# A change to a kernel

A Trainium2 kernel in raw Bass. Each change is traced through the code before it is run; then its result is given, and at the end why.

## The inputs

From the reference program:

~~~python
kernel_name = 'mk_decoder_postln_d1_seqx_r4_18b121'
~~~

The reference program's inputs, by name, type and shape:

~~~text
x: float32 [8, 112, 256]
ctx_1024: float32 [8, 375, 256]
mask_Bx1x1xS2_ff0: float32 [8, 1, 1, 375]
L0_attn_W1: float32 [256, 256]
L0_attn_b1: float32 [256]
L0_attn_W2: float32 [256, 256]
L0_attn_b2: float32 [256]
L0_attn_W3: float32 [256, 256]
L0_attn_b3: float32 [256]
L0_attn_W4: float32 [256, 256]
L0_attn_b4: float32 [256]
L0_xattn_cq_w: float32 [256, 256]
L0_xattn_cq_b: float32 [256]
L0_xattn_ck_w: float32 [256, 256]
L0_xattn_ck_b: float32 [256]
L0_xattn_cv_w: float32 [256, 256]
L0_xattn_cv_b: float32 [256]
L0_xattn_co_w: float32 [256, 256]
L0_xattn_co_b: float32 [256]
L0_xattn_co_g: float32 [256]
L0_xattn_co_be: float32 [256]
L0_xattn_sq_w: float32 [256, 256]
L0_xattn_sq_b: float32 [256]
L0_xattn_sk_w: float32 [256, 256]
L0_xattn_sk_b: float32 [256]
L0_xattn_sv_w: float32 [256, 256]
L0_xattn_sv_b: float32 [256]
L0_xattn_so_w: float32 [256, 256]
L0_xattn_so_b: float32 [256]
L0_xattn_so_g: float32 [256]
L0_xattn_so_be: float32 [256]
L0_xattn_fi_w: float32 [256, 1024]
L0_xattn_fi_b: float32 [1024]
L0_xattn_fo_w: float32 [1024, 256]
L0_xattn_fo_b: float32 [256]
L0_xattn_fo_g: float32 [256]
L0_xattn_fo_be: float32 [256]
L0_ffn_centroids: float32 [8, 256]
L0_ffn_gamma: float32 [8, 256]
L0_ffn_beta: float32 [8, 256]
L0_ffn_W1: float32 [8, 1024, 256]
L0_ffn_b1: float32 [8, 1024]
L0_ffn_W2: float32 [8, 256, 1024]
L0_ffn_b2: float32 [8, 256]
~~~

## The kernel

This version passes the check below. Parts that the changes do not touch are left out, as marked.

~~~python
import numpy as np
import concourse.bass as bass
from concourse import mybir
from contextlib import ExitStack
F32 = mybir.dt.float32
I32 = mybir.dt.int32
U32 = mybir.dt.uint32
ALU = mybir.AluOpType
ACT = mybir.ActivationFunctionType
AX = mybir.AxisListType
B, S, D, KX = 8, 112, 256, 375
H, HD = 16, 16
F, E = 1024, 8
C = D // 128
FC = F // 128
BLOCK = 128
BLOCKS = B * S // BLOCK
FEED = [(0, 1), (2, 3), (4, 5), (6,)]
KEPT_BLOCKS = 3
KP, KC = 125, 3
HG = 4
NG = H // HG
GROUPS = B * NG
HB = 128 // HD
VW = 3 * D // 2
SUB = 32
SUBS = 128 // SUB
PARTS = (B * S - 128) // SUB
MIXED = PARTS // SUBS
TILES = E + MIXED
MIXED_AT = 7
EXPERT_AT = [t if t < MIXED_AT else t - 1 for t in range(E + 1)]
PW = 3 * D + F
XW = D + 4
ALPHA, TOKEN, DEV, RSTD = range(D, XW)
NR = 6
BANKS = 8
EPS = 1e-5
FAR = 4096.0
RT = 4
PIECES = [FC * len(blocks) * BLOCK // 512 for blocks in FEED]
FIRST_PIECE = [sum(PIECES[:q]) for q in range(len(FEED) + 1)]
SELF_AT = 384
EXP_AT = KC * S
COLS = dict(b1=0, b2=2, b3=4, cqb=6, ckb=8, cvb=10, sqb=12, skb=14, svb=16, fib=18, cog=26, cobe=28,
            sog=30, sobe=32, gamma=34, beta=50, moeb1=66, cent=130)
NCOLS = 146
ROWS = ["b4", "cob", "cog", "cobe", "sob", "sog", "sobe", "fob", "fog", "fobe"]
WEIGHTS = ["W1", "W2", "W3", "W4", "cq", "ck", "cv", "co", "sq", "sk", "sv", "so"]
LAG = 8
LATE = 2
EARLY = 2
WARM = 4
WARM_FIRST = 6
ORDER = (
    "aqk*2 as aw as at av ck av ck ay at ab aqk ax cv ay cq ck av as qk ab cm qk at cm*3 aqk sh cv ax qk cm ay ck cm cq tk as ex cv*2 ab ex "
    "tk ex qk cm av cm ex cv qk av cm*2 cv sh ax at qk tk ex cm ex tk qk cm ex*2 cm*2 pv*2 qk as cm cq aqk at cy ay ck cb ck cm cv cx sh as "
    "ay tk ex tk ex sh sqk ex*2 av tk ex qk cm ex cm pv tk ex*2 as ck ab qk cm at cm pv qk ax sv sh cm cv ck cm cv cy tk ab cb ex qk cm cv*2 "
# ... lines 59 to 67 left out
def aqk_of(u):
    return u if u < 2 else u - u % 2
def batches_of_aqk(u):
    return [u] if u < 2 else [u, u + 1]
def steps():
    order, count = [], {}
    for word in ORDER.split():
        stage, _, times = word.partition("*")
        for _ in range(int(times or 1)):
            i = count.get(stage, 0)
            order.append((stage, i))
            count[stage] = i + (len(batches_of_aqk(i)) if stage == "aqk" else 1)
    for early, later in ((("sc", BLOCKS - LATE - 1), ("room", 0)), (("room", 0), ("sc", BLOCKS - LATE)), (("en", 0), ("ei", 0)), (("ei", 0), ("first", 0)), (("f2", 4), ("en", 1)), (("ei", 1), ("first", FC)), (("rk", BLOCKS - 1), ("tot", 0)),
                         (("f1", FIRST_PIECE[-1] - 1), ("ei", 0)), (("ex", 2 * (GROUPS + LAG) - 1), ("ei", 0))):
        assert order.index(early) < order.index(later), (early, later)
    return order
HALVES = C * B + LAG // 2
SETUP = 18
SETUP_DVE = 14
EARLY_PIECES = FIRST_PIECE[1 + next(q for q, blocks in enumerate(FEED) if BLOCKS - LATE - 1 in blocks)]
STEPS = steps()
def number(increments):
    count, before = 0, {}
    for stage in STEPS:
        if stage[0] in increments:
            before[stage] = count
            count += increments[stage[0]]
    return before, count
OUT_STAGES = dict(aw=4, aqk=2, av=1, ay=1, ax=1, ck=1, cv=1, cq=1, pv=1, cy=1, cx=1, sqk=2, sv=1, sy=1, sx=1, f2=1, sc=1, rk=1, room=1,
                  sh=1, f1=1, zx=1)
OUT_STAGES["as"], OUT_STAGES["at"] = 1, 1
OUT, N_OUT = number(OUT_STAGES)
BY_ACT = ("as", "at", "av", "ax", "ck", "cx", "sx", "zx", "f1")
SLOTS = [(n + k, stage[0] in BY_ACT) for stage, n in OUT.items() for k in range(OUT_STAGES[stage[0]])]
ACT_READS = {n: i for i, n in enumerate(n for n, by_act in SLOTS if by_act)}
DVE_READS = {n: i for i, n in enumerate(n for n, by_act in SLOTS if not by_act)}
VISIT, _ = number({"qk": 1, "tk": 1})
VISITED = list(VISIT)
MAXED, _ = number({"cm": 1})
EXPED, N_EXPED = number({"ex": 1})
LAST_BANKS = (4, 6, 7)
TILE_STAGES = ("wm", "ei", "first", "tot")
# ... lines 110 to 113 left out
    def age(b):
        return free_at[b]
# ... lines 116 to 134 left out
SLOT_BANK, SLOT_AFTER, VISIT_BANKS, VISIT_AFTER, TILE_AFTER = deal_banks()
OPENED, N_NORM = number(dict(ay=1, cy=1, sy=1, f2=1, zf=1))
FINISHED, _ = number(dict(ab=1, cb=1, sb=1, zf=1, zb=1))
FINISHES = dict(ay="ab", cy="cb", sy="sb", f2="zf", zf="zb")
RESID, _ = number({"as": 1, "ab": 1, "cb": 1})
MOVES = [[(u, u * (BLOCK - S), S, 0)] * (u < BLOCKS) + [(u - 1, 0, u * (BLOCK - S), BLOCK - u * (BLOCK - S))] * (u > 0) for u in range(B)]
MADE, _ = number({"sb": 1})
KEPT, _ = number({"cq": 1})
def decoder_layer(nc, xT, xrow, ctxT, mask, weights, fi, fo, cols, rows, vb, b2rows, expert_rows, moe, x_slots, x_more, out):
    ctx = ExitStack()
    with ctx:
        def sb(name, shape, dt=F32):
            return ctx.enter_context(nc.sbuf_tensor(name, shape, dt))
        def sem(name):
            return ctx.enter_context(nc.semaphore(name))
        MOE_WORDS = E * 2 * C * F
        ARENA = 48898
        arena = sb("arena", [128, ARENA])
        top = [0]
        def take(words):
            top[0] += words
            assert top[0] <= ARENA, top
            return arena[:, top[0] - words:top[0]]
        def ring(words, shape, n=2):
            names, sizes = shape
            return take(n * words).rearrange(f"p (r {' '.join(names)}) -> p r {' '.join(names)}", r=n, **dict(zip(names, sizes)))
# ... lines 161 to 198 left out
        fi_end = top[0]
        resid = take(B * D).rearrange("p (u d) -> p u d", u=B)
        ybuf = take(NR * D).rearrange("p (r d) -> p r d", r=NR)
        x3T = take(C * B * S).rearrange("p (c n) -> p c n", c=C)
        x5T = ring(C * BLOCK, (("c", "s"), (C, BLOCK)))
        hiddenT = take(FC * KEPT_BLOCKS * BLOCK).rearrange("p (f n) -> p f n", f=FC)
        zero = arena[:, top[0] - 2 * XW:top[0]].rearrange("p (r w) -> p r w", r=2)
        pairs = hiddenT.rearrange("p f n -> p (f n)")[:, 0:8 * C * S]
        QTa, KTa = [pairs[:, t * 4 * C * S:(t + 1) * 4 * C * S].rearrange("p (r c s) -> p r c s", r=2, c=C) for t in range(2)]
        assert 8 * C * S + 2 * XW <= FC * KEPT_BLOCKS * BLOCK
        moved_rows = take(2 * D).rearrange("p (r d) -> p r d", r=2)
        fo_at = top[0]
        fo_sb = take(FC * D).rearrange("p (f d) -> p f d", f=FC)
        spread = take(len(ROWS) * D).rearrange("p (r d) -> p r d", r=len(ROWS))
        R = {name: spread[0:128 if name in ("sog", "sobe", "fob", "fog") else S, i] for i, name in enumerate(ROWS)}
        row_bias = {"c": v_bias[:, 0], "s": v_bias[:, 1]}
        W = {name: (wA, wC, wS)[i // 4][:, i % 4] for i, name in enumerate(WEIGHTS)}
# ... lines 216 to 221 left out
        assert XW + D <= (BLOCKS - LATE) * BLOCK
        def at_late(words, at):
            assert MOE_WORDS + at + words <= ARENA
            return arena[:, MOE_WORDS + at:MOE_WORDS + at + words]
        xsT = at_late(2 * C * 128, 0).rearrange("p (r c s) -> p r c s", r=2, c=C)
        hidT = at_late(2 * F, 512).rearrange("p (r f s) -> p r f s", r=2, f=FC)
        xs = at_late(4 * XW, 2560).rearrange("p (r d) -> p r d", r=4)
        early_x, early_xn = [xs_early, xs[:, 1]], [xsn_early, at_late(D, 2048)]
        xsn = at_late(2 * D, 3600).rearrange("p (r d) -> p r d", r=2)
        yrow = at_late(2 * D, 4112).rearrange("p (r d) -> p r d", r=2)
        ys = at_late(2 * D, 4624).rearrange("p (r d) -> p r d", r=2)
        params = at_late(3 * PW, 6080).rearrange("p (r w) -> p r w", r=3)
        b2_sb = at_late(E * D, 11520).rearrange("p (e d) -> p e d", e=E)
        hid_rows = at_late(F, 13568)
        part_ge = at_late(PARTS * (E - 1), 14592).rearrange("p (k e) -> p k e", k=PARTS)
        part_expert = at_late(PARTS, 14760)
        over = at_late(E * PARTS, 14784).rearrange("p (e k) -> p e k", e=E)
        slot_ge = at_late(MIXED * (E - 1), 14976).rearrange("p (m e) -> p m e", m=MIXED)
        assert 3 * PW <= 11520 - 6080 and fi_end == MOE_WORDS + 2048 and fo_at == MOE_WORDS + 11520
        xrows = sb("xrows", [128, B, XW])
# ... lines 242 to 254 left out
        meanvar = sb("meanvar", [128, NR, 2])
        vareps = sb("vareps", [128, NR, 1])
        rstd = sb("rstd", [128, NR, 1])
# ... lines 258 to 279 left out
        token_slot2 = sb("token_slot2", [128, B], U32)
# ... lines 281 to 283 left out
        base = sb("base", [128, E])
# ... lines 285 to 292 left out
        psum = ctx.enter_context(nc.psum_tensor("banks", [128, BANKS * 512], F32))
# ... lines 294 to 296 left out
        def col(name, i=0, p=128):
            return consts[0:p, COLS[name] + i:COLS[name] + i + 1]
        w_first, w_second, w_third, w_cross, w_out, w_self, w_ffn = [sem(n) for n in "w_first w_second w_third w_cross w_out w_self w_ffn".split()]
        consts_in, b4_in, cob_in, rows_in, v_bias_in, x_first_in, x_second_in, x_early_in, x_late_in, xrow_first_in, xrow_second_in, xrow_in, v_bias_late_in, w_query, zero_in, moe_b2_in = [sem(n) for n in (
            "consts_in", "b4_in", "cob_in", "rows_in", "v_bias_in", "x_first_in", "x_second_in", "x_early_in", "x_late_in", "xrow_first_in", "xrow_second_in", "xrow_in", "v_bias_late_in", "w_query", "zero_in", "moe_b2_in")]
# ... lines 302 to 314 left out
            "e_chain p_chain x5_varied x5_rstd best_ready best_scaled exped alphaed picked placed scattered totals more_placed "
            "more_scattered moe_in0 t_normed t_xT_full t_xT_ready t_gained t_rows_full t_rows_ready t_hid_full t_hid_ready "
            "t_y_full t_based t_y_added t_stats t_rstd t_y_ready "
            "early_in early_normed counted").split()]
        moe_in = [moe_in0] + [sem(f"moe_in{e}") for e in range(1, E)]
        x1_moved, rows_moved = [[sem(f"{name}_moved{u}") for u in range(B)] for name in ("x1", "rows")]
        y_sent = (sem("y_sent0"), sem("y_sent1"))
        tile_in = [sem(f"tile_in{i}") for i in range(4)]
        params_in = [sem(f"params_in{i}") for i in range(3)]
        part_in = [sem(f"part_in{k}") for k in range(SUBS)]
        block = ctx.enter_context(nc.Block())
        def first_wait(engine):
            waited = {}
            def after(sem, count):
                if waited.get(sem, 0) >= count:
                    return
                waited[sem] = count
                engine.wait_ge(sem, count)
            return after
        def out_slot_read(n):
            return (act_read, ACT_READS[n] + 1) if n in ACT_READS else (dve_read, DVE_READS[n] + 1)
        def out_read(stage, i, k=0):
            return out_slot_read(OUT[stage, i] + k)
        def bank_read(reader):
            if reader[0] == "slot":
                return out_slot_read(reader[1])
            stage, i = VISITED[reader[1]]
            half = reader[2]
            return (negmax_ready, MAXED["cm", 2 * i + half] + 1) if stage == "qk" else (probs_ready, EXPED["ex", 2 * i + half] + 1)
        def half_scores(v, half):
            b = VISIT_BANKS[v][half]
            return banks[:, b:b + 2]
        def heads_at(i):
            m, u = i % C, max(0, (i - LAG // 2) // C)
            at = cross_heads_at + m * S
            step = self_heads_at + m * B * S + u * S - at
            assert S <= step and at + 2 * step <= ARENA
            return arena[:, at:at + 2 * step].rearrange("p (k x) -> p k x", k=2)[:, :, 0:S]
        def kinds_of(i):
            return range(0 if i < GROUPS else 1, 2 if i >= LAG else 1)
        def pieces(i):
            q = next(q for q in range(len(FEED)) if i < FIRST_PIECE[q + 1])
            blocks, per = FEED[q], FC // PIECES[q]
            return q, blocks, range((i - FIRST_PIECE[q]) * per, (i - FIRST_PIECE[q] + 1) * per)
        def batches_moved(engine, sems, j):
            for u in (j, j + 1):
                engine.wait_ge(sems[u], 16 * len(MOVES[u]))
        def halves(i):
            return [(kind, h) for kind, h in ((0, i), (1, i - LAG // 2)) if 0 <= h < C * B]
        def group(n):
            u, g = divmod(n, NG)
            return u, g, g // 2, g % 2
        def mixed(t):
            return 0 if t == MIXED_AT else t - E if t > E else None
        def tile_rows(t):
            src, n = (x_slots, EXPERT_AT[t]) if mixed(t) is None else (x_more, mixed(t))
            return src[n * 128:(n + 1) * 128, :]
        def parts_used(engine):
            engine.wait_ge(more_placed, 3)
            return engine.value_load(parts_total[0:1, 0:1], min_val=0, max_val=PARTS)
        def when_used(engine, used, t):
            return engine.If(used > SUBS * (t - E))
        @block.sync
        def _(sp):
            def move_x1(u):
                sp.wait_ge(x1_biased, KEPT["cq", u] + 1)
                for j, lo, hi, at in MOVES[u]:
                    sp.dma_start(x1[at:at + hi - lo, j], moved_x1[lo:hi, u % 2]).then_inc(x1_moved[u], 16)
            def move_rows(u):
                sp.wait_ge(resid_ready, RESID["cb", u] + 1)
                for j, lo, hi, at in MOVES[u]:
                    sp.dma_start(resid[at:at + hi - lo, j], moved_rows[lo:hi, u % 2]).then_inc(rows_moved[u], 16)
            def place_mask(u):
                sp.wait_ge(*out_read("ck", C * u + C - 1))
                for p in range(2):
                    sp.dma_start(keysT[HD * (1 - p) + 1:128:2 * HD, u % 2, :, p], mask[u:u + 1].unsqueeze(1).to_broadcast([HG, C, KX]))\
                        .then_inc(mask_in[u % 2], 16)
            def load_expert(e):
                sp.dma_start(moe_w[:, e], moe[e]).then_inc(moe_in[e], 16)
# ... lines 394 to 417 left out
            for u in range(2, B):
# ... lines 419 to 423 left out
                move_x1(u - 1)
                if u >= 3:
                    move_rows(u - 3)
                if u == 2:
                    sp.wait_ge(setup, SETUP)
                    for t in range(TILES):
                        sp.dma_start(tile_rows(t), zero[:, t % 2]).then_inc(zero_in, 16)
                if 3 <= u < 5:
                    sp.dma_start(fi_sb[:, u - 3], fi[:, u - 3]).then_inc(w_ffn, 16)
                if 5 <= u < 7:
                    half = slice((u - 5) * FC // 2, (u - 4) * FC // 2)
                    sp.dma_start(fo_sb[:, half], fo[:, half]).then_inc(w_ffn, 16)
                if u == B - 2:
# ... lines 437 to 447 left out
            load_expert(4)
            sp.wait_ge(*out_read("sy", BLOCKS - 1))
            sp.wait_ge(x1_moved[B - 1], 16 * len(MOVES[B - 1]))
            load_expert(5)
            load_expert(6)
            sp.wait_ge(scattered, 16 * (BLOCKS - LATE))
            sp.wait_ge(*out_read("f1", EARLY_PIECES - 1))
            sp.dma_start(xs_early, x_slots[0:128, :]).then_inc(early_in, 16)
            sp.wait_ge(*out_read("f2", 4))
            sp.dma_start(xs[:, 1], tile_rows(1)).then_inc(tile_in[1], 16)
            sp.wait_ge(out_full, OUT["f2", BLOCKS - 1] + 1)
            sp.dma_start(b2_sb.rearrange("p e d -> p (e d)"), b2rows.to_broadcast([128, E * D])).then_inc(moe_b2_in, 16)
            sp.wait_ge(dve_read, len(DVE_READS))
            sp.wait_ge(act_read, len(ACT_READS))
            sp.wait_ge(scattered, 16 * BLOCKS)
            def load_tile(t):
                if t == MIXED_AT:
                    sp.wait_ge(more_scattered, 16 * BLOCKS)
                if t > 4:
                    sp.wait_ge(t_stats, t - 3)
                sp.dma_start(xs[:, t % 4], tile_rows(t)).then_inc(tile_in[t % 4], 16)
            for t in range(EARLY, E + 1):
                load_tile(t)
                if t == 4:
                    load_expert(7)
            used = parts_used(sp)
            with ExitStack() as further:
                for t in range(E + 1, TILES):
                    further.enter_context(when_used(sp, used, t))
                    load_tile(t)
            for t in (E - 1, E):
                sp.wait_ge(y_sent[t % 2], 16 * (t // 2 + 1))
        @block.tensor
        def _(pe):
            pe_after = first_wait(pe)
            mm = nc.tensor.matmul
            def out_slot(n):
                if SLOT_AFTER[n] is not None:
                    pe_after(*bank_read(SLOT_AFTER[n]))
                return bank[SLOT_BANK[n]]
            def score_strips(v):
                for reader in VISIT_AFTER[v]:
                    if reader is not None:
                        pe_after(*bank_read(reader))
                return [bank[b + k] for b in VISIT_BANKS[v] for k in range(2)]
            def tile_banks():
                for reader in TILE_AFTER:
                    pe_after(*bank_read(reader))
            def project_T(slot, w, src):
                dst = out_slot(slot)
                for m in range(C):
                    for k in range(C):
                        last = mm(dst[:, m * S:(m + 1) * S], w[:, k, m * 128:(m + 1) * 128], src[:, k], start=k == 0, stop=k == C - 1)
                last.then_inc(out_full, 1)
            def project_keys(slot, m, src):
                dst = out_slot(slot)
                for k in range(C):
                    last = mm(dst[:, 0:KX], W["ck"][:, k, m * 128:(m + 1) * 128], src[:, k], start=k == 0, stop=k == C - 1)
                last.then_inc(out_full, 1)
            def project_rows(slot, src, w, rows=S):
                dst = out_slot(slot)
                for k in range(C):
                    last = mm(dst[0:rows, 0:D], src[:, k], w[:, k], start=k == 0, stop=k == C - 1)
                last.then_inc(out_full, 1)
            def transposed_rows(dst, src, n, full):
                for m in range(C):
                    last = nc.tensor.transpose(dst[:, m * n:(m + 1) * n], src[:, m * 128:(m + 1) * 128], ident[0:n, 0:n])
                last.then_inc(full, 1)
            def first_layer(t, chunks_of=range(FC)):
                w1 = moe_w[:, EXPERT_AT[t], 0:C * F].rearrange("p (c f) -> p c f", c=C)
                for f in chunks_of:
                    for c in range(C):
                        last = mm(bank[2 * (t % 2) + f // 4][:, f % 4 * 128:(f % 4 + 1) * 128],
                                  w1[:, c, f * 128:(f + 1) * 128], xsT[:, t % 2, c], start=c == 0, stop=c == C - 1)
                    if f % 4 == 3:
                        last.then_inc(t_hid_full, 1)
            def second_layer(t):
                w2 = moe_w[:, EXPERT_AT[t], C * F:].rearrange("p (f d) -> p f d", f=FC)
                for f in range(FC):
                    if f % 4 == 0:
                        pe.wait_ge(t_hid_ready, 2 * t + f // 4 + 1)
                    last = mm(bank[6 + t % 2][:, 0:D], hidT[:, t % 2, f], w2[:, f], start=f == 0, stop=f == FC - 1)
                last.then_inc(t_y_full, 1)
            def tile_transposed(j):
                pe.wait_ge(t_normed, j + 1)
                if j >= 2:
                    pe.wait_ge(t_xT_ready, j - 1)
                for c in range(C):
                    last = nc.tensor.transpose(bank[4 + j % 2][:, c * 128:(c + 1) * 128],
                                               xsn[:, j % 2, c * 128:(c + 1) * 128], ident[:, :])
                last.then_inc(t_xT_full, 1)
# ... lines 539 to 762 left out
            def hidden_of_rows(t, half):
                pe.wait_ge(t_rows_ready, 2 * mixed(t) + half + 1)
                for f in range(4):
                    last = nc.tensor.transpose(bank[2 * (t % 2) + half][:, f * 128:(f + 1) * 128],
                                               hid_rows[:, (4 * half + f) * 128:(4 * half + f + 1) * 128], ident[:, :])
                last.then_inc(t_hid_full, 1)
# ... lines 769 to 819 left out
        def _(dve):
# ... lines 821 to 823 left out
            def link(ins):
                chain[0] += 1
                ins.then_inc(dve_chain, 1)
            def linked():
                dve.wait_ge(dve_chain, chain[0])
# ... lines 829 to 848 left out
            def full(n):
                dve_after(out_full, n + 1)
                return bank[SLOT_BANK[n]]
            def been_used(stage, i):
                if i >= 0:
                    dve_after(out_full, OUT[stage, i] + 1)
            def heads_of(dst, src, bias):
                def pairs(rows):
                    return rows.rearrange("p (a h d) -> p a h d", h=2, d=HD)
                return v.tensor_tensor(dst.rearrange("p (a x d) -> p a x d", x=3, d=HD)[:, :, 0::2], pairs(src), pairs(bias), ALU.add)
            def add_bias(dst, src, bias):
                return v.tensor_tensor(dst, src[:, 0:C * S].rearrange("p (c s) -> p c s", c=C),
                                       consts[:, COLS[bias]:COLS[bias] + C].unsqueeze(2).to_broadcast([128, C, S]), ALU.add)
# ... lines 862 to 874 left out
            def take_stats(k, n):
                v.bn_stats(stats[0:n, k % NR], ybuf[0:n, k % NR]).then_inc(dve_chain, 1)
                chain[0] += 1
                linked()
                v.bn_aggr(meanvar[0:n, k % NR], stats[0:n, k % NR]).then_inc(stats_ready, 1)
            for stage, i in STEPS:
# ... lines 881 to 975 left out
                elif stage == "f2":
                    k = open_norm(stage, i)
                    src = full(slot)
                    dve_after(rows_made, MADE["sb", i] + 1)
                    v.tensor_tensor(ybuf[:, k % NR], src[:, 0:D], resid[:, i], ALU.add).then_inc(dve_read, 1)
                    dve_after(*out_slot_read(slot))
                    take_stats(k, BLOCK)
# ... lines 983 to 1022 left out
                elif stage == "sc":
# ... lines 1024 to 1033 left out
                    linked()
                    v.tensor_scalar(onehot[:, i], marked[:, :], first[:, i:i + 1], None, ALU.is_equal).then_inc(picked, 1)
                    dve_after(picked, i + 1)
                    if i == BLOCKS - LATE - 1:
# ... lines 1038 to 1044 left out
                    dve_after(rstd_ready, k + 1)
                    v.tensor_scalar(best[:, i:i + 1], best[:, i:i + 1], rstd[:, k % NR], 0.5, ALU.mult, ALU.mult).then_inc(best_scaled, 1)
                elif stage == "al":
                    dve_after(exped, i + 1)
                    v.tensor_scalar(xrows[:, i, ALPHA:ALPHA + 1], ex[:, i:i + 1], 0.25, 0.25, ALU.mult, ALU.add).then_inc(alphaed, 1)
                elif stage == "rk":
                    src = full(slot)
# ... lines 1052 to 1058 left out
                    linked()
                    v.tensor_scalar(token_slot[:, i:i + 1], slotf[:, i:i + 1], spare[:, 0, i:i + 1], None, ALU.min).then_inc(placed, 1)
                elif stage == "room":
                    v.tensor_scalar(room[0:1], full(slot)[0:1, 0:EARLY], -1.0, 128.0, ALU.mult, ALU.add).then_inc(dve_read, 1)
# ... lines 1063 to 1073 left out
            def place_rest():
                ec = [0]
                def elink(ins):
                    ec[0] += 1
                    ins.then_inc(e_chain, 1)
                    dve.wait_ge(e_chain, ec[0])
                dve.wait_ge(totals, 1)
                v.tensor_tensor(over[:, :, :], total_of.unsqueeze(2).to_broadcast([128, E, PARTS]),
                                thr[:, :].unsqueeze(1).to_broadcast([128, E, PARTS]), ALU.is_gt)\
                    .then_inc(more_placed, 1)
                dve.wait_ge(more_placed, 1)
                elink(v.reduce_sum(nmore[:, :], over[:, :, :], axis=AX.X))
                elink(v.tensor_copy(ends[:, 0:1], nmore[:, 0:1]))
# ... lines 1087 to 1095 left out
                elink(v.tensor_tensor(slotf[:, n], slotf[:, n], past[:, n], ALU.max))
                v.tensor_tensor(token_slot2[:, n], slotf[:, n], spare[:, 1, n], ALU.min).then_inc(more_placed, 1)
            def name_parts():
                ec = [0]
                def elink(ins):
                    ec[0] += 1
                    ins.then_inc(p_chain, 1)
                    dve.wait_ge(p_chain, ec[0])
# ... lines 1104 to 1111 left out
                v.tensor_copy(slot_expert[:, :], expertf[:, :])
                v.tensor_copy(parts_total[:, :], ends[:, E - 1:]).then_inc(more_placed, 1)
            def normalise_tile(j):
                dve.wait_ge(tile_in[j % 4], 16 * (j // 4 + (j % 4 > 0)))
                x = xs[:, j % 4]
# ... lines 1117 to 1129 left out
                v.tensor_copy(tile_token[:, j:j + 1], x[:, TOKEN:TOKEN + 1])
            def base_tile(j):
                if j <= 1:
                    dve.wait_ge(moe_b2_in, 16)
                dve.wait_ge(t_normed, j + 1)
                m = mixed(j)
                x = xs[:, j % 4] if j else xs_early
                v.scalar_tensor_tensor(x[:, 0:D], b2_sb[:, EXPERT_AT[j]] if m is None else params[:, m % 3, 2 * D:3 * D],
                                       x[:, ALPHA:ALPHA + 1], x[:, 0:D], ALU.mult, ALU.add).then_inc(t_based, 1)
            def gain_tile(j):
                dve.wait_ge(t_xT_full, j + 1)
                if j >= 2:
                    dve.wait_ge(t_hid_full, 2 * (j - 1))
                if mixed(j) is not None:
                    v.tensor_copy(xsT[:, j % 2].rearrange("p c s -> p (c s)"), bank[4 + j % 2][:, 0:D]).then_inc(t_xT_ready, 1)
                    return
                for c in range(C):
                    last = v.tensor_scalar(xsT[:, j % 2, c], bank[4 + j % 2][:, c * 128:(c + 1) * 128], col("gamma", EXPERT_AT[j] * C + c), col("beta", EXPERT_AT[j] * C + c),
                                           ALU.mult, ALU.add)
                last.then_inc(t_xT_ready, 1)
            def rows_tile(j):
                m = mixed(j)
                if m:
                    dve.wait_ge(t_hid_full, 2 * (j if m > 1 else MIXED_AT + 1))
                for half in range(2):
                    dve.wait_ge(t_rows_full, 2 * m + half + 1)
                    at = slice(half * F // 2, (half + 1) * F // 2)
                    v.tensor_tensor(hid_rows[:, at], bank[2 * (j % 2) + half][:, :], params[:, m % 3, 3 * D:][:, at], ALU.add)\
                        .then_inc(t_rows_ready, 1)
            def add_tile(j):
                if j >= 2:
                    dve.wait_ge(t_y_ready, j - 1)
                dve.wait_ge(t_based, j + 1)
                dve.wait_ge(t_y_full, j + 1)
                x = xs[:, j % 4] if j else xs_early
                v.scalar_tensor_tensor(yrow[:, j % 2], bank[6 + j % 2][:, 0:D], x[:, ALPHA:ALPHA + 1], x[:, 0:D], ALU.mult, ALU.add)\
                    .then_inc(t_y_added, 1)
                dve.wait_ge(t_y_added, j + 1)
                link(v.bn_stats(stats[:, (N_NORM + j) % NR], yrow[:, j % 2]))
                linked()
                v.bn_aggr(meanvar[:, (N_NORM + j) % NR], stats[:, (N_NORM + j) % NR]).then_inc(t_stats, 1)
            def finish_tile(j):
                dve.wait_ge(t_rstd, j + 1)
                if j >= 2:
                    dve.wait_ge(y_sent[j % 2], 16 * (j // 2))
                v.tensor_scalar(ys[:, j % 2], yrow[:, j % 2], meanvar[:, (N_NORM + j) % NR, 0:1], rstd[:, (N_NORM + j) % NR], ALU.subtract, ALU.mult)\
                    .then_inc(t_y_ready, 1)
            for t in range(EARLY):
                v.tensor_copy(tile_token[:, t:t + 1], early_x[t][:, TOKEN:TOKEN + 1]).then_inc(t_normed, 1)
            normalise_tile(EARLY)
            place_rest()
            gain_tile(EARLY)
            name_parts()
            for t in range(EARLY - 1):
                base_tile(t)
                add_tile(t)
            base_tile(EARLY - 1)
            used = None
            for t in range(EARLY - 1, E + 2):
                for j, step in ((t, rows_tile), (t + 1, gain_tile), (t + 2, normalise_tile), (t - 1, finish_tile), (t, add_tile), (t + 1, base_tile)):
                    if t == 5 and step == add_tile:
                        used = parts_used(dve)
                    if 0 <= j <= E and (j, step) != (EARLY, gain_tile) and not (step == rows_tile and mixed(j) is None):
                        step(j)
            with ExitStack() as further:
                for t in range(E + 1, TILES):
# ... lines 1196 to 1199 left out
        def _(act):
# ... lines 1201 to 1206 left out
            def full(n):
                act_after(out_full, n + 1)
                return bank[SLOT_BANK[n]]
            for stage, i in STEPS:
# ... lines 1211 to 1266 left out
                elif stage == "zx":
                    if i >= 2:
                        act_after(out_full, OUT["sc", i - 2] + 1)
                    a.activation(x5T[:, i % 2], full(slot)[:, 0:C * BLOCK].rearrange("p (c s) -> p c s", c=C), ACT.Copy).then_inc(act_read, 1)
                elif stage == "f1":
                    q, blocks, chunks_of = pieces(i)
# ... lines 1273 to 1314 left out
        def _(pool):
            pool_after = first_wait(pool)
            g = nc.gpsimd
            g.memset(ident[:, :], 0.0).then_inc(pool_setup, 1)
            pool.wait_ge(pool_setup, 1)
            g.affine_select(out=ident[:, :], in_=ident[:, :], compare_op=ALU.not_equal, fill=1.0, base=0, pattern=[[-1, 128]],
                            channel_multiplier=1).then_inc(setup, 1)
            g.memset(values[:, 0], 1.0).then_inc(setup, 1)
            g.memset(values[:, 1], 1.0).then_inc(setup, 1)
            g.memset(vrows[:, :], 1.0).then_inc(setup, 1)
            g.memset(scal[:, 0:1], EPS).then_inc(setup, 1)
            g.memset(scal[:, 1:2], -0.5).then_inc(setup, 1)
            g.memset(zero, 0.0).then_inc(setup, 1)
            g.memset(scal[:, 2:3], EPS / 4).then_inc(setup, 1)
            g.memset(lower[:, :], 1.0).then_inc(pool_setup, 1)
            g.memset(ones[:, :], 1.0).then_inc(setup, 1)
            pool.wait_ge(pool_setup, 2)
            g.affine_select(out=lower[:, :], in_=lower[:, :], compare_op=ALU.is_gt, fill=0.0, base=0, pattern=[[1, BLOCK]],
                            channel_multiplier=-1).then_inc(setup, 1)
            g.iota(rev[:, :], pattern=[[-1, E]], base=E, channel_multiplier=0,
                   allow_small_or_imprecise_dtypes=True).then_inc(setup, 1)
# ... lines 1336 to 1340 left out
                g.iota(spare[:, c], pattern=[[128, B]], base=tiles * 128, channel_multiplier=1,
                       allow_small_or_imprecise_dtypes=True).then_inc(setup, 1)
            g.iota(token[:, :], pattern=[[BLOCK, B]], base=0, channel_multiplier=1,
                   allow_small_or_imprecise_dtypes=True).then_inc(setup, 1)
            pool.wait_ge(setup, 16)
            g.tensor_copy(xrows[:, :, TOKEN], token[:, :]).then_inc(setup, 1)
            g.iota(zero[:, :, TOKEN], pattern=[[128, 2]], base=B * S, channel_multiplier=1,
                   allow_small_or_imprecise_dtypes=True).then_inc(setup, 1)
            vareps_count = [0]
            def inverse_deviation(k, rows, stats_sem, ready_sem, n, eps=0):
                pool.wait_ge(stats_sem, n + 1)
                g.tensor_tensor(vareps[0:rows, k % NR], meanvar[0:rows, k % NR, 1:2], scal[0:rows, eps:eps + 1], ALU.add).then_inc(vareps_ready, 1)
                vareps_count[0] += 1
                pool.wait_ge(vareps_ready, vareps_count[0])
                g.tensor_tensor(rstd[0:rows, k % NR], vareps[0:rows, k % NR], scal[0:rows, 1:2], ALU.pow).then_inc(ready_sem, 1)
            chain = 0
            for stage, i in STEPS:
# ... lines 1358 to 1378 left out
                elif stage == "zn":
                    k = OPENED["zf", i]
                    pool_after(rstd_ready, k + 1)
                    if i >= 2:
                        pool_after(x5_rstd, 2 * (i - 1))
                    g.tensor_scalar(x5_var[:, i % 2], meanvar[:, k % NR, 1:2], 1.0 + EPS, EPS * EPS, ALU.mult, ALU.add).then_inc(x5_varied, 1)
                    g.tensor_tensor(xrows[:, i, DEV:DEV + 1], vareps[:, k % NR], rstd[:, k % NR], ALU.mult).then_inc(x5_rstd, 1)
                    pool_after(x5_varied, i + 1)
                    g.tensor_tensor(xrows[:, i, RSTD:RSTD + 1], x5_var[:, i % 2], scal[:, 1:2], ALU.pow).then_inc(x5_rstd, 1)
                elif stage == "al":
                    if i == 0:
# ... lines 1390 to 1397 left out
                    g.indirect_dma_start(out=x_slots, out_offset=bass.IndirectOffsetOnAxis(ap=token_slot[:, i:i + 1], axis=0),
                                         in_=xrows[:, i], in_offset=None, bounds_check=(E + B) * 128 - 1).then_inc(scattered, 16)
                elif stage in ("cb", "sb"):
                    if stage == "cb" and i == 0:
# ... lines 1402 to 1411 left out
                    dst = moved_rows[0:S, i % 2] if stage == "cb" else resid[:, i]
                    g.tensor_tensor(dst, ybuf[0:n, k % NR], R[gain], ALU.mult).then_inc(pool_chain, 1)
                    chain += 1
                    pool_after(pool_chain, chain)
                    g.tensor_tensor(dst, dst, R[shift], ALU.add).then_inc(resid_ready if stage == "cb" else rows_made, 1)
            def send(j):
                pool.wait_ge(t_y_ready, j + 1)
                if j >= 2:
                    pool.wait_ge(y_sent[j % 2], 16 * (j // 2))
                g.indirect_dma_start(out=out, out_offset=bass.IndirectOffsetOnAxis(ap=tile_token[:, j:j + 1], axis=0),
                                     in_=ys[:, j % 2], in_offset=None, bounds_check=B * S + 255).then_inc(y_sent[j % 2], 16)
            def gather_params(m):
                if m >= 3:
                    pool.wait_ge(t_y_added, 1 + (MIXED_AT if m == 3 else E + m - 3))
                g.indirect_dma_start(out=params[:, m % 3], out_offset=None, in_=expert_rows,
                                     in_offset=bass.IndirectOffsetOnAxis(ap=slot_expert[:, m:m + 1], axis=0),
                                     bounds_check=E - 1).then_inc(params_in[m % 3], 16)
            def gather_part(m, k):
                pool.wait_ge(t_y_full, k + 1 if m == 0 else 1 + (MIXED_AT if m == 1 else E + m - 1))
                g.indirect_dma_start(out=moe_w[:, k], out_offset=None, in_=moe.rearrange("e p w -> (e p) w"),
                                     in_offset=bass.IndirectOffsetOnAxis(ap=part_row[:, SUBS * m + k:SUBS * m + k + 1], axis=0),
                                     bounds_check=E * 128 - 1).then_inc(part_in[k], 16)
            used = None
            for t in range(E + 1):
                if t:
                    send(t - 1)
                if 0 < t < E:
                    inverse_deviation(N_NORM + t, 128, t_stats, t_rstd, t, eps=2)
                for b in ((0, 1, 2, 3, 4, 5), (6,))[t] if t < 2 else ():
                    if b == 0:
                        pool.wait_ge(more_placed, 2)
                    g.indirect_dma_start(out=x_more, out_offset=bass.IndirectOffsetOnAxis(ap=token_slot2[:, b:b + 1], axis=0),
                                         in_=xrows[:, b], in_offset=None, bounds_check=(MIXED + B) * 128 - 1).then_inc(more_scattered, 16)
                if t == 0:
                    inverse_deviation(N_NORM + t, 128, t_stats, t_rstd, t, eps=2)
                    pool.wait_ge(more_placed, 3)
                if t == 1:
                    gather_params(0)
                    gather_part(0, 0)
                if 1 <= t < SUBS:
                    gather_part(0, t)
                if t == 4:
                    used = parts_used(pool)
                if t >= 6:
                    with pool.If(used > SUBS * (t - 5)):
                        gather_params(t - 5)
# ... lines 1458 to 1463 left out
            with ExitStack() as further:
                for t in range(E + 1, TILES):
# ... lines 1466 to 1469 left out
                            gather_params(t - 5)
                    if t + 1 < TILES:
                        with pool.If(used > SUBS * (t + 1 - E)):
                            for k in range(SUBS):
                                gather_part(t + 1 - E, k)
                    send(t)
                    further.callback(pool.wait_ge, y_sent[t % 2], 16 * (t // 2 + 1))
def kernel(**inputs):
    import concourse.bacc as bacc
    from concourse.bass_utils import run_bass_kernel_spmd
    a = {n: np.ascontiguousarray(v) for n, v in inputs.items()}
    at, xa, mo = "L0_attn_", "L0_xattn_", "L0_ffn_"
    def chunks(w):
        return w.reshape(-1, 128, w.shape[-1]).transpose(1, 0, 2)
    def columns(v):
        return v.reshape(-1, 128).T
    x = a["x"]
    w = [a[at + "W1"], a[at + "W2"], a[at + "W3"].T, a[at + "W4"]]
    w += [a[xa + n + "_w"] for n in ("cq", "ck", "cv", "co", "sq", "sk", "sv", "so")]
    cols = [a[at + n] for n in ("b1", "b2", "b3")]
    cols += [a[xa + n] for n in ("cq_b", "ck_b", "cv_b", "sq_b", "sk_b", "sv_b", "fi_b", "co_g", "co_be", "so_g", "so_be")]
    cols += [a[mo + n] for n in ("gamma", "beta", "b1")]
    cent = chunks(a[mo + "centroids"].T).reshape(128, -1)
    rows = [a[at + "b4"]] + [a[xa + n] for n in ("co_b", "co_g", "co_be", "so_b", "so_g", "so_be", "fo_b", "fo_g", "fo_be")]
    moe1 = a[mo + "W1"].transpose(0, 2, 1).reshape(E, C, 128, F).transpose(0, 2, 1, 3).reshape(E, 128, C * F)
    moe2 = a[mo + "W2"].transpose(0, 2, 1).reshape(E, FC, 128, D).transpose(0, 2, 1, 3).reshape(E, 128, FC * D)
    arrays = {
        "xT": x.reshape(B, S, C, 128).transpose(3, 0, 2, 1),
        "xrow": x.transpose(1, 0, 2),
        "ctxT": a["ctx_1024"].reshape(B, KX, C, 128).transpose(0, 3, 2, 1),
        "mask": a["mask_Bx1x1xS2_ff0"].reshape(B, KX),
        "weights": np.stack([chunks(m) for m in w], axis=1),
        "fi": chunks(a[xa + "fi_w"]),
        "fo": chunks(a[xa + "fo_w"]),
        "cols": np.concatenate([columns(c) for c in cols] + [cent], axis=1),
        "rows": np.concatenate(rows).reshape(1, -1),
        "vb": np.stack([a[xa + "cv_b"], a[xa + "sv_b"]]),
        "b2rows": a[mo + "b2"].reshape(1, E * D),
        "expert_rows": np.concatenate([a[mo + n] for n in ("gamma", "beta", "b2", "b1")], axis=1),
        "moe": np.concatenate([moe1, moe2], axis=2),
    }
    arrays = {n: np.ascontiguousarray(v) for n, v in arrays.items()}
    nc = bacc.Bacc("TRN2", target_bir_lowering=False, num_devices=1)
    ap = {n: nc.dram_tensor(n, v.shape, mybir.dt.from_np(v.dtype), kind="ExternalInput").ap() for n, v in arrays.items()}
    x_slots = nc.dram_tensor("x_slots", ((E + B) * 128, XW), F32, kind="Internal").ap()
    x_more = nc.dram_tensor("x_more", ((MIXED + B) * 128, XW), F32, kind="Internal").ap()
    out = nc.dram_tensor("out", (B * S + 256, D), F32, kind="ExternalOutput").ap()
    decoder_layer(nc, **ap, x_slots=x_slots, x_more=x_more, out=out)
    r = run_bass_kernel_spmd(nc, [arrays], core_ids=[0])
    return r.results[0]["out"][0:B * S].reshape(B, S, D)
~~~

## The check

Each version is built for the chip and then run in the instruction-level simulator with its race detector on. The run must end, and the outputs must be finite and agree with the reference within bounds. A version can fail by a data race, a semaphore race, a deadlock, NaN or inf, wrong values, a read of memory that it has not written, or a refusal by the build. The simulator fills memory that was never written with NaN and refuses most reads of bytes that still belong to an earlier tile.

## Change 1, to the kernel above

~~~diff
--- before.py
+++ after.py
@@ -49,6 +49,7 @@
 WEIGHTS = ["W1", "W2", "W3", "W4", "cq", "ck", "cv", "co", "sq", "sk", "sv", "so"]
 LAG = 8
 LATE = 2
+SENT = 4
 EARLY = 2
 WARM = 4
 WARM_FIRST = 6
@@ -229,7 +230,7 @@
         early_x, early_xn = [xs_early, xs[:, 1]], [xsn_early, at_late(D, 2048)]
         xsn = at_late(2 * D, 3600).rearrange("p (r d) -> p r d", r=2)
         yrow = at_late(2 * D, 4112).rearrange("p (r d) -> p r d", r=2)
-        ys = at_late(2 * D, 4624).rearrange("p (r d) -> p r d", r=2)
+        ys = at_late(SENT * D, 4624).rearrange("p (r d) -> p r d", r=SENT)
         params = at_late(3 * PW, 6080).rearrange("p (r w) -> p r w", r=3)
         b2_sb = at_late(E * D, 11520).rearrange("p (e d) -> p e d", e=E)
         hid_rows = at_late(F, 13568)
@@ -318,7 +319,7 @@
             "early_in early_normed counted").split()]
         moe_in = [moe_in0] + [sem(f"moe_in{e}") for e in range(1, E)]
         x1_moved, rows_moved = [[sem(f"{name}_moved{u}") for u in range(B)] for name in ("x1", "rows")]
-        y_sent = (sem("y_sent0"), sem("y_sent1"))
+        y_sent = [sem(f"y_sent{i}") for i in range(SENT)]
         tile_in = [sem(f"tile_in{i}") for i in range(4)]
         params_in = [sem(f"params_in{i}") for i in range(3)]
         part_in = [sem(f"part_in{k}") for k in range(SUBS)]
@@ -475,8 +476,8 @@
                 for t in range(E + 1, TILES):
                     further.enter_context(when_used(sp, used, t))
                     load_tile(t)
-            for t in (E - 1, E):
-                sp.wait_ge(y_sent[t % 2], 16 * (t // 2 + 1))
+            for t in range(E + 1 - SENT, E + 1):
+                sp.wait_ge(y_sent[t % SENT], 16 * (t // SENT + 1))
         @block.tensor
         def _(pe):
             pe_after = first_wait(pe)
@@ -1170,9 +1171,9 @@
                 v.bn_aggr(meanvar[:, (N_NORM + j) % NR], stats[:, (N_NORM + j) % NR]).then_inc(t_stats, 1)
             def finish_tile(j):
                 dve.wait_ge(t_rstd, j + 1)
-                if j >= 2:
-                    dve.wait_ge(y_sent[j % 2], 16 * (j // 2))
-                v.tensor_scalar(ys[:, j % 2], yrow[:, j % 2], meanvar[:, (N_NORM + j) % NR, 0:1], rstd[:, (N_NORM + j) % NR], ALU.subtract, ALU.mult)\
+                if j >= SENT:
+                    dve.wait_ge(y_sent[j % SENT], 16 * (j // SENT))
+                v.tensor_scalar(ys[:, j % SENT], yrow[:, j % 2], meanvar[:, (N_NORM + j) % NR, 0:1], rstd[:, (N_NORM + j) % NR], ALU.subtract, ALU.mult)\
                     .then_inc(t_y_ready, 1)
             for t in range(EARLY):
                 v.tensor_copy(tile_token[:, t:t + 1], early_x[t][:, TOKEN:TOKEN + 1]).then_inc(t_normed, 1)
@@ -1186,7 +1187,7 @@
             base_tile(EARLY - 1)
             used = None
             for t in range(EARLY - 1, E + 2):
-                for j, step in ((t, rows_tile), (t + 1, gain_tile), (t + 2, normalise_tile), (t - 1, finish_tile), (t, add_tile), (t + 1, base_tile)):
+                for j, step in ((t, rows_tile), (t + 1, gain_tile), (t + 2, normalise_tile), (t, add_tile), (t + 1, base_tile), (t - 1, finish_tile)):
                     if t == 5 and step == add_tile:
                         used = parts_used(dve)
                     if 0 <= j <= E and (j, step) != (EARLY, gain_tile) and not (step == rows_tile and mixed(j) is None):
@@ -1416,10 +1417,10 @@
                     g.tensor_tensor(dst, dst, R[shift], ALU.add).then_inc(resid_ready if stage == "cb" else rows_made, 1)
             def send(j):
                 pool.wait_ge(t_y_ready, j + 1)
-                if j >= 2:
-                    pool.wait_ge(y_sent[j % 2], 16 * (j // 2))
+                if j >= SENT:
+                    pool.wait_ge(y_sent[j % SENT], 16 * (j // SENT))
                 g.indirect_dma_start(out=out, out_offset=bass.IndirectOffsetOnAxis(ap=tile_token[:, j:j + 1], axis=0),
-                                     in_=ys[:, j % 2], in_offset=None, bounds_check=B * S + 255).then_inc(y_sent[j % 2], 16)
+                                     in_=ys[:, j % SENT], in_offset=None, bounds_check=B * S + 255).then_inc(y_sent[j % SENT], 16)
             def gather_params(m):
                 if m >= 3:
                     pool.wait_ge(t_y_added, 1 + (MIXED_AT if m == 3 else E + m - 3))
@@ -1431,24 +1432,25 @@
                 g.indirect_dma_start(out=moe_w[:, k], out_offset=None, in_=moe.rearrange("e p w -> (e p) w"),
                                      in_offset=bass.IndirectOffsetOnAxis(ap=part_row[:, SUBS * m + k:SUBS * m + k + 1], axis=0),
                                      bounds_check=E * 128 - 1).then_inc(part_in[k], 16)
+            def scatter_more(b):
+                g.indirect_dma_start(out=x_more, out_offset=bass.IndirectOffsetOnAxis(ap=token_slot2[:, b:b + 1], axis=0),
+                                     in_=xrows[:, b], in_offset=None, bounds_check=(MIXED + B) * 128 - 1).then_inc(more_scattered, 16)
             used = None
-            for t in range(E + 1):
-                if t:
-                    send(t - 1)
-                if 0 < t < E:
+            pool.wait_ge(more_placed, 2)
+            for b in range(4):
+                scatter_more(b)
+            inverse_deviation(N_NORM, 128, t_stats, t_rstd, 0, eps=2)
+            pool.wait_ge(more_placed, 3)
+            gather_params(0)
+            gather_part(0, 0)
+            for b in range(4, BLOCKS):
+                scatter_more(b)
+            gather_part(0, 1)
+            for t in range(1, E + 1):
+                send(t - 1)
+                if t < E:
                     inverse_deviation(N_NORM + t, 128, t_stats, t_rstd, t, eps=2)
-                for b in ((0, 1, 2, 3, 4, 5), (6,))[t] if t < 2 else ():
-                    if b == 0:
-                        pool.wait_ge(more_placed, 2)
-                    g.indirect_dma_start(out=x_more, out_offset=bass.IndirectOffsetOnAxis(ap=token_slot2[:, b:b + 1], axis=0),
-                                         in_=xrows[:, b], in_offset=None, bounds_check=(MIXED + B) * 128 - 1).then_inc(more_scattered, 16)
-                if t == 0:
-                    inverse_deviation(N_NORM + t, 128, t_stats, t_rstd, t, eps=2)
-                    pool.wait_ge(more_placed, 3)
-                if t == 1:
-                    gather_params(0)
-                    gather_part(0, 0)
-                if 1 <= t < SUBS:
+                if 2 <= t < SUBS:
                     gather_part(0, t)
                 if t == 4:
                     used = parts_used(pool)
@@ -1473,7 +1475,7 @@
                             for k in range(SUBS):
                                 gather_part(t + 1 - E, k)
                     send(t)
-                    further.callback(pool.wait_ge, y_sent[t % 2], 16 * (t // 2 + 1))
+                    further.callback(pool.wait_ge, y_sent[t % SENT], 16 * (t // SENT + 1))
 def kernel(**inputs):
     import concourse.bacc as bacc
     from concourse.bass_utils import run_bass_kernel_spmd
~~~

### Trace

1. The hunks in order.
 - `SENT = 4` is a new constant.
 - `ys` grows from 2 to 4 rows of D = 256 words at late offset 4624.
 - `y_sent` becomes a list of `SENT` semaphores.
 - SP's closing waits run over four tiles, with `% SENT` and `// SENT`.
 - `finish_tile` uses `ys[:, j % SENT]` and waits from j = 4.
 - In the DVE loop, `finish_tile` of t - 1 moves from before `add_tile` to after `base_tile`.
 - `send` uses the same ring of four.
 - `scatter_more` is a new helper. The Pool prologue is unrolled: four scatters, tile 0's deviation, `gather_params(0)`, `gather_part(0, 0)`, three scatters, `gather_part(0, 1)`. The loop then starts at t = 1.
 - The last Pool callback is re-indexed.

2. Space of `ys`. It now covers late words 4624 to 5648; before, it ended at 5136. The next printed late tensor is `params` at 6080, so no printed late tensor is hit. Underneath, counting from `fi_end` = late 2048: `resid` 2048–4096, `ybuf` 4096–5632 (6 × 256), `x3T` 5632–7424, `x5T` 7424–7936, `hiddenT` 7936–11008, `moved_rows` 11008–11520. That lands on `fo_at`, as the assert demands. The new rows 2 and 3 therefore lie over `ybuf` slots 4 and 5 and the first 16 words of `x3T`.

3. Can an old reader of `ybuf` or `x3T` still be active when `finish_tile(2)` writes row 2 or `finish_tile(3)` writes row 3? DVE has passed `normalise_tile(2)`, which begins with a wait on `tile_in[2]`. SP issues that load only after `dve_read`, `act_read` and `scattered` reach their full counts. Pool's reads of `ybuf` in "sb" precede `rows_made`, which "f2" awaits. The full read counts cover every projection that read `x3T`, because each of its outputs was evacuated.

4. Where `xs_early` and `xsn_early` lie is left out (lines 216 to 221). The assert `XW + D <= (BLOCKS - LATE) * BLOCK` and SP's wait on "f1" before loading suggest the start of `x3T`. Would row 3's last 16 words then destroy tile 0's input? `finish_tile(3)` runs on DVE in the trip t = 4. The last use of `xs_early` is `add_tile(0)`, before the loop, followed by `dve.wait_ge(t_y_added, 1)`. Even in that placement the write is later and ordered.

5. The same placement would put `xsn_early` at 5892–6148, over the start of `params[:, 0]` at 6080. `gather_params(0)` now comes before `send(0)`, so the removed wait is `t_y_ready >= 1`, along with `t_stats >= 2` from the second deviation. What remains is `t_stats >= 1` in tile 0's `inverse_deviation` and `more_placed >= 3`. `t_stats` 1 follows `add_tile(0)`, which waited `t_y_full >= 1`, the end of tile 0's `second_layer`. The transposes that read tile 0's normalised rows come before that on PE, so the gather is ordered behind them.

6. Operands of the early gathers. `slot_expert` is copied just before the `parts_total` copy that makes `more_placed` 3, and the Trainium skill gives VectorE a strict FIFO, so the later increment covers the earlier write. `part_row`'s producer is not printed (`name_parts` is partly left out), but `gather_part(0, 0)` still follows the `more_placed >= 3` wait. Its target `moe_w[:, 0]` is guarded by `t_y_full >= 1`, and `moe_w[:, 1]` by `t_y_full >= 2`, so expert weights are overwritten only after their tile's last matmul.

7. Scatters. Blocks 0–3 and then `range(4, BLOCKS)` = 4, 5, 6 make seven, so `more_scattered` ends at 112 = 16 * BLOCKS, the value SP awaits before loading tile 7. `token_slot2` is ready at `more_placed >= 2`, which is waited once before the first scatter. The wait is no longer under `b == 0` but still precedes all seven.

8. Does Pool block early in a cycle? After the first four scatters it stops at `t_stats >= 1`. DVE reaches `add_tile(0)` after `place_rest` and `name_parts`, whose increments come from DVE itself in the printed lines, and the old Pool stood at the same wait after six scatters. It stops next at `t_y_full >= 2` in `gather_part(0, 1)`, before `send(0)`. Tile 1's output needs early data and expert 1's weights, and its bank 7 is on its first use. DVE's trip t = 1 is `normalise_tile(3)`, `add_tile(1)`, `base_tile(2)`, `finish_tile(0)`, and only the last needs Pool: `t_rstd >= 1`, already issued. Tile 3's load has no `t_stats` wait. No edge returns to `send(0)`.

9. DVE order with two `yrow` rows. Trip 2: `add_tile(2)` writes `yrow[:, 0]` and waits `t_y_ready >= 1`, given by `finish_tile(0)` at the end of trip 1. Trip 5: `add_tile(5)` writes row 1 and needs 4; `finish_tile(3)` closed trip 4. `finish_tile(4)` then reads row 0, untouched by `add_tile(5)`. Trip 9 runs only `finish_tile(8)`. The `meanvar` and `rstd` rings have six slots, so one extra tile in flight fits. `used` is still set at t = 5 at `add_tile`.

10. Steady Pool trip t: `send(t - 1)` awaits `finish_tile(t - 1)`, which now follows `add_tile(t)` and so tile t's `t_y_full`. Does tile t need Pool work placed after `send(t - 1)`? Tile 7 needs `gather_part(0, 0..3)`, issued by trip 3, and `params` 0, issued in the prologue. Tile 8 uses expert 7, loaded by SP. Of Pool's work here, SP's tile 7 load needs only the prologue's scatters, and the loads from tile 5 on need `t_stats >= t - 3`, made by `add_tile(t - 4)`. `finish_tile(t - 1)` needs `t_rstd >= t`, from trip t - 1. `gather_params(3)` at trip 8 needs `t_y_added >= 8`, set by `add_tile(7)`. The graph stays acyclic in printed lines. The end of trip 8 on Pool (lines 1458 to 1463), parts of PE and the further DVE tiles are left out.

11. The `y_sent` counts. Slot 0 takes tiles 0, 4, 8, 12; slot 1 takes 1, 5, 9, 13; slot 2 takes 2, 6, 10; slot 3 takes 3, 7, 11. SP's closing waits are tile 5: 32, tile 6: 32, tile 7: 32, tile 8: 48. All nine unconditional tiles are covered, since a slot's count includes its earlier tile. `finish_tile(4)` waits 16 on slot 0 and `finish_tile(8)` waits 32, the sends that read the same `ys` row.

12. Could increments of two sends mix, which the Trainium skill warns of for DMAs sharing a semaphore? `send(j)` waits `16 * (j // SENT)` before issuing, so each semaphore has one transfer in flight. Tile 9's send needs slot 1 at 32 first, so SP's 32 cannot be met by tile 9. The callbacks unwind from tile 13 (64) to tile 9 (48), each inside its own condition. Two extra semaphores are allocated; the total cannot be formed from the printed lines.

13. Weighing. No fault was found. The riskiest new access is the early `gather_params(0)`/`gather_part(0, 1)` pair, closed by `pool.wait_ge(t_y_full, k + 1 ...)` and the `t_stats` wait in `inverse_deviation`. Next is `ys` row 3 over `x3T`, closed by DVE's `t_y_added` wait. The residual risk is the unprinted tail of trip 8 and any hidden tensor in late words 5136–5648. The forecast is that the version passes.

Verdict before the run: it passes the check (chance of passing: 87 in 100).

### Result

The version failed with a data race.

~~~text
RaceCondition: Single-core race (core 0)
WRITE(out) without proper synchronization with prior op WRITE(out) that updates y_sent0 to 16, but this WRITE only waited on y_sent0 >= 0. Both are SDMA packets (numbered per (queue, engine) ring, over the whole run, in the order their producers registered them): prior is packet #17 on SWDGE queue 0 (qPoolDynamic) engine 7; current is packet #20 on SWDGE queue 0 (qPoolDynamic) engine 7: same ring (engine 7), but no packet from #17 up to (not including) #20 carries DMB or WB, and a bit on the later packet itself orders nothing before it. Remedy: DMB or WB on the earlier packet (or one between t [cut]
Prior Instruction I-5933 :  PL DMACopy out=[dt.float32@out_set:[[256, 1152], [1, 256]]] in=[dt.float32@arena_set+37392:[[48898, 128], [1, 256]], dt.uint32@tile_token_set:[[14, 128], [1, 1]], R[Pool_val_1151_5931]] queue=qPoolDynamic mode=Copy oob_is_err=True cce_op=AluOpType.bypass single_packet=False ant_dge_precooked=False  update:S[y_sent0]+=16
Current Instruction I-5953 :  PL DMACopy out=[dt.float32@out_set:[[256, 1152], [1, 256]]] in=[dt.float32@arena_set+37904:[[48898, 128], [1, 256]], dt.uint32@tile_token_set+2:[[14, 128], [1, 1]], R[Pool_val_1151_5951]] queue=qPoolDynamic mode=Copy oob_is_err=True cce_op=AluOpType.bypass single_packet=False ant_dge_precooked=False  update:S[y_sent2]+=16
~~~

## Trying a fix

The message names two scatters into `out`: the prior one raises `y_sent0` (tile 0), the current one uses `tile_token` column 2 and raises `y_sent2` (tile 2). It waited only on `y_sent0 >= 0`; its remedy text is cut. Unfilled slots keep the token of `zero[:, t % 2]`, whose `iota` gives `B * S` plus 128 per parity. Tiles 0 and 2 can therefore write the same spare rows. The old `pool.wait_ge(y_sent[j % 2], ...)` in `send` ordered such tiles; `j % SENT` leaves tile j unordered after tile j - 2, and one ring does not order write after write. A repair can await tile j - 2's send. Doing it in `send` covers the conditional tiles too and keeps four `ys` rows, whereas more spare rows would enlarge `zero` beside left-out lines.

~~~diff
--- before.py
+++ after.py
@@ -1418,6 +1418,6 @@
             def send(j):
                 pool.wait_ge(t_y_ready, j + 1)
-                if j >= SENT:
-                    pool.wait_ge(y_sent[j % SENT], 16 * (j // SENT))
+                if j >= 2:
+                    pool.wait_ge(y_sent[(j - 2) % SENT], 16 * ((j - 2) // SENT + 1))
                 g.indirect_dma_start(out=out, out_offset=bass.IndirectOffsetOnAxis(ap=tile_token[:, j:j + 1], axis=0),
                                      in_=ys[:, j % SENT], in_offset=None, bounds_check=B * S + 255).then_inc(y_sent[j % SENT], 16)
~~~

`send(2)` now awaits `y_sent0 >= 16`, and `send(6)` awaits 32 there, so scatters of one parity follow each other. `send(j - 2)` had already awaited tile j - 4, so each semaphore still has one transfer in flight. The new waits need only DMAs already issued, hence no cycle, and no space changes. What remains is a fault that the first race hid: the left-out end of trip 8, or a left-out tensor under the new `ys` rows. That risk looks small. Chance of passing: 88 in 100.

The patched version passed the check.

The run confirms that making `send(j)` await tile j - 2's scatter removes the reported race and lets the run end with right values; the patched version was not run on a chip. This cures the fault. It gives up the overlap of same-parity scatters, filler or not, and Pool's later work waits with them, but `finish_tile` keeps four `ys` rows. Four filler blocks, with `zero`, the `iota`, the bound and `out` enlarged to match, would be another place to mend.

## Why change 1 failed

The rule comes from the message and the Trainium skill: a later packet on one ring is not ordered after an earlier packet's write, so the ring does not supply the order; a wait on the completion semaphore does. Before the change, the `y_sent[j % 2]` waits in `send` and `finish_tile` did so, because source row and filler block then had the same period of two.

On a chip the rows are dropped by `[0:B * S]`, and real tokens appear to have one row each, so returned values should survive: only the checker objects (not run).

The trace in hindsight. Steps 11 and 12 are true as far as they go but stopped short, and step 13's "No fault was found" and its forecast, built on them, were wrong. They checked "the sends that read the same `ys` row" and "each semaphore has one transfer in flight", treating `send` as only a reader of `ys`. No step asked which rows of `out` two sends in flight write.

The printed code carried the old depth of two in `zero[:, t % 2]`, the iota `[[128, 2]]`, `bounds_check=B * S + 255` and an `out` of `B * S + 256` rows. The diff changed none of them, although the bound stands on a line that it edited. The patched version leaves them at two and makes `send` wait at that depth again.

The space figures of step 2 and the wait counts of step 11 recount correctly.

To carry over. When a ring of DMA sources is deepened, list the destinations of every pair newly in flight too, including the filler rows that unused slots scatter to, and look for other lines that still encode the old depth.
